# A change to a kernel

A Trainium2 kernel in Tile for eight cores. Each change is traced through the code before it is run; then its result is given, and at the end why.

## The inputs

From the reference program:

~~~python
kernel_name = 'mk_xattn_ffn_d1_seqx_r8_f7040b'
~~~

The reference program's inputs, by name, type and shape, before any split over the cores:

~~~text
x: bfloat16 [16, 128, 256]
ctx_2048: bfloat16 [16, 128, 256]
L0_xattn_Wq: bfloat16 [512, 256]
L0_xattn_Wk: bfloat16 [256, 64]
L0_xattn_Wv: bfloat16 [256, 64]
L0_xattn_Wsk: bfloat16 [256, 64]
L0_xattn_Wsv: bfloat16 [256, 64]
L0_xattn_Wo: bfloat16 [256, 256]
L0_ffn_w1: bfloat16 [1024, 256]
L0_ffn_w2: bfloat16 [256, 1024]
~~~

## The kernel

This version passes the check below. Parts that the changes do not touch are left out, as marked.

~~~python
import ml_dtypes
import numpy as np
import concourse.bass as bass
import concourse.tile as tile
from concourse import mybir
from concourse.libnrt import CoreAddress, get_dma_mask_from_physical, logical_to_physical_core_id
ACT = mybir.ActivationFunctionType
ALU = mybir.AluOpType
ENG = mybir.EngineType
BF = mybir.dt.bfloat16
F16 = mybir.dt.float16
F32 = mybir.dt.float32
AX = mybir.AxisListType
EPS = 1e-5
MAGIC = 1536.0
NEG = -1.0e30
MASKED = -3.0e4
RSQ8 = 1.0 / np.sqrt(8.0)
Q_CLIP, K_CLIP, SHIFT = 6.0, 2.375, 31.0
DEN_MIN, DEN_MAX = 1e-30, 1e34
ALL = [list(range(8))]
def input_shard_spec():
    eight = ("core_a", "core_b", "hbm")
    return {
        "x": (eight, None, None),
        "ctx_2048": (eight, None, None),
        "L0_ffn_w1": (eight, None),
        "L0_ffn_w2": (None, eight),
    }
def _bias_table():
    kk = np.arange(32)[:, None]
    qq = np.arange(32)[None, :]
    def lane(delta, window):
        ok = (delta >= 0) & (delta < window)
        return delta, ok
    main = [lane(32 + qq - kk, 64), lane(32 + qq - kk, 32), lane(qq - kk, 64), lane(qq - kk, 32)]
    extra = [lane(qq - kk, 64), lane(qq - kk, 32), lane(64 + qq - kk, 64), lane(64 + qq - kk, 64)]
    out = np.zeros((128, 8, 3, 4, 32), np.float32)
    for h in range(32):
        slope = 2.0 ** (-8.0 * h / 32)
        for t, lanes in enumerate((main, main, extra)):
            for l, (delta, ok) in enumerate(lanes):
                r = 32 * ((l + (h // 4) % 2) % 4)
                out[r : r + 32, h // 4, t, h % 4] = np.where(ok, -slope * delta - SHIFT, MASKED)
    return out.reshape(128, 3072).astype(np.float16)
def _distance_table():
    key, query = np.arange(128)[None, :], np.arange(128)[:, None]
    delta = query - key
    parts = [np.where((delta >= 0) & (delta < w), -delta, NEG) for w in (64, 32)]
    return np.concatenate(parts, axis=1).astype(np.float32)
def kernel(tc, ins, outs):
    nc = tc.nc
    out = outs[0]
    x, ctxt = ins["x"], ins["ctx_2048"]
    bias_d = nc.inline_tensor(_bias_table(), name="bias_tab")
    ident_d = nc.inline_tensor(np.eye(128, dtype=np.float32).astype(ml_dtypes.bfloat16), name="ident_tab")
    gm = np.zeros((128, 4), np.float32)
    for p in range(128):
        gm[p, (p % 32) // 8] = 1.0
# ... lines 60 to 66 left out
    ):
        def bank(shape, dtype, name, b):
            return ps_pool.tile(shape, dtype, name=name, offset=2048 * b)
        xs = cp.tile([128, 2, 256], BF, name="xs")
        cs = cp.tile([128, 2, 256], BF, name="cs")
        wq = cp.tile([128, 4, 256], BF, name="wq")
        wk = cp.tile([128, 2, 2, 64], BF, name="wk")
        wv = cp.tile([128, 2, 2, 64], BF, name="wv")
        wo = cp.tile([128, 2, 256], BF, name="wo")
        woc = cp.tile([128, 2, 257], BF, name="woc")
        ws = cp.tile([128, 2, 256], BF, name="ws")
        bt = cp.tile([128, 8, 3, 128], F16, name="bt")
        idb = cp.tile([128, 128], BF, name="idb")
        idh = cp.tile([128, 128], F16, name="idh")
        gmask = cp.tile([128, 4], BF, name="gmask")
        gmask32 = cp.tile([128, 4], F32, name="gmask32")
        qc = [cp.tile([128, 2, 128], BF, name=f"qc{b}") for b in range(2)]
        kraw = [cp.tile([128, 2, 4, 2, 32], BF, name=f"kraw{b}") for b in range(2)]
        ind = cp.tile([128, 25, 128], BF, name="ind")
        onesb = cp.tile([128, 1], BF, name="onesb")
        dn = cp.tile([128, 4, 16], F32, name="dn")
        flag = cp.tile([128, 1], F32, name="flag")
        flags = cp.tile([128, 8, 1], F32, name="flags")
        unsafe = cp.tile([128, 1], mybir.dt.int32, name="unsafe")
        mhalf = cp.tile([128, 4], F32, name="mhalf")
        ones = cp.tile([128, 128], F32, name="ones")
        warm = cp.tile([128, 512], BF, name="warm")
        dummy = cp.tile([128, 1], F32, name="dummy")
        wkx = cp.tile([128, 2, 2, 8, 4, 8], BF, name="wkx")
        vt = [cp.tile([128, 6, 8, 32], BF, name=f"vt{b}") for b in range(2)]
        atc = cp.tile([128, 2, 2, 128], BF, name="atc")
        atx = [cp.tile([128, 2, 128], BF, name=f"atx{b}") for b in range(2)]
        kt = [cp.tile([128, 2, 4, 2, 32], BF, name=f"kt{b}") for b in range(2)]
        kx = [cp.tile([128, 2, 3, 128], BF, name=f"kx{b}") for b in range(2)]
        qb = [cp.tile([128, 2, 4, 128], BF, name=f"qb{b}") for b in range(2)]
        pv = [None, None]
        ss = cp.tile([128, 2], F32, name="ss")
        rs = cp.tile([128, 8, 2], F32, name="rs")
        wt_mine = cp.tile([128, 4, 128], BF, name="wt_mine")
        wt = cp.tile([128, 8, 4, 128], BF, name="wt")
        mine = [cp.tile([128, 256], BF, name=f"mine{b}") for b in range(2)]
        ev = [cp.tile([128, 8, 256], BF, name=f"ev{b}") for b in range(2)]
        irms = cp.tile([128, 2], F32, name="irms")
        rms = cp.tile([128, 2], F32, name="rms")
        V, S, G, T = nc.vector, nc.scalar, nc.gpsimd, nc.tensor
# ... lines 112 to 115 left out
            ) as cc,
        ):
            sem_ss, sem_wt, sem_fl = cc.sems[:3]
            btv = bias_d[:, :].rearrange("p (h t c) -> p h t c", h=8, t=3)
            nc.sync.dma_start(out=xs[:], in_=x.rearrange("b t d -> t b d"))
            S.dma_start(out=cs[:], in_=ctxt.rearrange("b t d -> t b d"))
            nc.sync.dma_start(out=idb[:], in_=ident_d[:, :])
            S.dma_start(out=wk[:, 0], in_=ins["L0_xattn_Wsk"].rearrange("(k p) c -> p k c", p=128))
            nc.sync.dma_start(out=wk[:, 1], in_=ins["L0_xattn_Wk"].rearrange("(k p) c -> p k c", p=128))
            nc.sync.dma_start(out=wq[:], in_=ins["L0_xattn_Wq"].rearrange("(k p) c -> p k c", p=128))
            nc.sync.dma_start(out=gmask[:], in_=gmask_d[:, :])
            nc.sync.dma_start(out=bt[:, 0:2], in_=btv[:, 0:2])
            nc.sync.dma_start(out=ws[:, 0], in_=ins["L0_ffn_w1"][:, :])
            nc.sync.dma_start(
                out=ws[:, 1].rearrange("p (k f) -> p k f", k=2),
                in_=ins["L0_ffn_w2"].rearrange("(k p) f -> p k f", p=128),
            )
            nc.sync.dma_start(out=bt[:, 2:4], in_=btv[:, 2:4])
            nc.sync.dma_start(out=wv[:, 0], in_=ins["L0_xattn_Wsv"].rearrange("(k p) c -> p k c", p=128))
            nc.sync.dma_start(out=wv[:, 1], in_=ins["L0_xattn_Wv"].rearrange("(k p) c -> p k c", p=128))
            nc.sync.dma_start(out=bt[:, 4:8], in_=btv[:, 4:8])
            nc.sync.dma_start(out=wo[:], in_=ins["L0_xattn_Wo"].rearrange("(k p) c -> p k c", p=128))
            V.memset(warm[:].bitcast(F32), 0.0)
            V.memset(dummy[:], 0.0)
            for b in range(2):
                V.memset(vt[b][:].rearrange("p t h d -> p (t h d)").bitcast(F32), 0.0)
            S.activation(out=dummy[:], in_=dummy[:], func=ACT.Exp)
            G.memset(mhalf[:, 0:2], -0.5)
            G.memset(mhalf[:, 2:4], 0.5)
# ... lines 145 to 148 left out
            def init_v(b):
                for ty, lo, n in ((0, 0, 4), (1, 0, 4), (2, 0, 4), (3, 0, 2), (4, 3, 1), (5, 2, 1)):
                    for l in range(lo, lo + n) if n < 4 else (None,):
                        r = slice(0, 128) if l is None else slice(32 * l, 32 * l + 32)
                        G.memset(vt[b][r, ty, :, cols[ty] + 8 : cols[ty] + 9], 1.0)
            G.memset(kx[0][:], 0.0)
            init_v(0)
            G.tensor_copy(out=idh[:], in_=idb[:])
            def expand_k(s, eng):
                eng(
                    out=wkx[:, s].rearrange("p k h g d -> p (k h) g d"),
                    in_=wk[:, s].rearrange("p k (h d) -> p (k h) d", d=8).unsqueeze(2).broadcast_to([128, 16, 4, 8]),
                )
            expand_k(0, S.copy)
            def wake(n, bk):
                t = bank([128, 512], F32, f"wake{wake.n}", bk)
                wake.n += 1
                for _ in range(n):
                    T.matmul(t[:], warm[:, 0:128], warm[:], start=True, stop=True, skip_group_check=True)
            wake.n = 0
            wake(6, 2)
            mvs, rstd, xn, xc, xh = [], [], [], [], []
            for b in range(2):
                st = wp.tile([128, V.BN_STATS_DIM], F32, name=f"st{b}")
                mv = cp.tile([128, 3], F32, name=f"mv{b}")
                V.bn_stats(out=st[:], in_=xs[:, b])
                V.bn_aggr(out=mv[:, 0:2], in_=st[:])
                V.tensor_scalar(out=mv[:, 2:3], in0=mv[:, 1:2], scalar1=EPS, scalar2=None, op0=ALU.add)
                r = cp.tile([128, 1], F32, name=f"rstd{b}")
                G.tensor_tensor(out=r[:], in0=mv[:, 2:3], in1=mhalf[:, 0:1], op=ALU.pow)
                mvs.append(mv)
                rstd.append(r)
                xn.append(cp.tile([128, 256], BF, name=f"xn{b}"))
                xc.append(cp.tile([128, 257], F32, name=f"xc{b}"))
                xh.append(cp.tile([128, 2, 257], BF, name=f"xh{b}"))
                if b == 0:
                    expand_k(1, G.tensor_copy)
            G.tensor_copy(out=gmask32[:], in_=gmask[:])
            tpc = bank([128, 4, 128], BF, "tpc", 4)
            for b in range(2):
                for c in range(2):
                    T.transpose(tpc[:, 2 * b + c], cs[:, b, c * 128 : c * 128 + 128], idb[:])
            S.copy(out=atc[:].rearrange("p b k t -> p (b k) t"), in_=tpc[:])
            wake(1, 2)
            def norm(b):
                V.tensor_scalar(
                    out=xn[b][:], in0=xs[:, b], scalar1=mvs[b][:, 0:1], scalar2=rstd[b][:, 0:1], op0=ALU.subtract, op1=ALU.mult
                )
            def norm_turn(b):
                tp = bank([128, 2, 128], BF, f"tpx{b}", (5, 4)[b])
                for c in range(2):
                    T.transpose(tp[:, c], xn[b][:, c * 128 : c * 128 + 128], idb[:])
                V.tensor_copy(out=atx[b][:], in_=tp[:])
            def act(b, s, kc):
                return atc[:, b, kc] if s == 0 else atx[b][:, kc]
            kps, qps = {}, {}
            def proj_kq(b, ch):
                if b == 0 or ch == 0:
                    nch = 1 if b == 0 else 2
                    kt_ = bank([128, nch, 2, 128], F32, f"kp{b}{ch}", ((0, 4)[ch], 7)[b])
                    qt_ = bank([128, nch, 128], F32, f"qp{b}{ch}", ((1, 5)[ch], 4)[b])
                    for k in range(nch):
                        kps[b, ch + k] = kt_[:, k]
                        qps[b, ch + k] = qt_[:, k : k + 1]
                kp, qp = kps[b, ch], qps[b, ch]
                for s in range(2):
                    for kc in range(2):
                        T.matmul(
                            kp[:, s],
                            wkx[:, s, kc, 4 * ch : 4 * ch + 4].rearrange("p h g d -> p (h g d)"),
                            act(b, s, kc),
                            start=(kc == 0),
                            stop=(kc == 1),
                        )
                for kc in range(4):
                    T.matmul(
                        qp[:, 0], wq[:, kc, ch * 128 : ch * 128 + 128], act(b, kc // 2, kc % 2), start=(kc == 0), stop=(kc == 3)
                    )
            def evac_k(b, ch):
                S.activation(
                    out=kraw[b][:, ch].rearrange("p c s k -> p s c k"),
                    in_=kps[b, ch].rearrange("p s (c k) -> p s c k", k=32), func=ACT.Copy, scale=RSQ8,
                )
            def clip_k(b, ch):
                V.tensor_scalar(
                    out=kt[b][:, ch].rearrange("p c s k -> p (c s k)"), in0=kraw[b][:, ch].rearrange("p c s k -> p (c s k)"),
                    scalar1=K_CLIP, scalar2=-K_CLIP, op0=ALU.min, op1=ALU.max,
                )
            def extra_k(b, chs):
                G.tensor_copy(out=kx[b][:, chs, 0, 0:64], in_=kt[b][:, chs, 0].rearrange("p h s k -> p h (s k)"))
                G.tensor_copy(out=kx[b][:, chs, 1, 96:128], in_=kt[b][:, chs, 0, 0])
                G.tensor_copy(out=kx[b][:, chs, 2, 64:96], in_=kt[b][:, chs, 1, 0])
            def clip_q(b, ch):
                V.tensor_scalar(
                    out=qc[b][:, ch], in0=qps[b, ch][:, 0], scalar1=Q_CLIP, scalar2=-Q_CLIP, op0=ALU.min, op1=ALU.max
                )
            def mask_q(b, ch, n=4):
                V.tensor_tensor(
                    out=qb[b][:, ch, 0:n],
                    in0=qc[b][:, ch].unsqueeze(1).broadcast_to([128, n, 128]),
                    in1=gmask[:, 0:n].unsqueeze(2).broadcast_to([128, n, 128]),
                    op=ALU.mult,
                )
                for g in range(n, 4):
                    S.activation(out=qb[b][:, ch, g], in_=qc[b][:, ch], func=ACT.Copy, scale=gmask32[:, g : g + 1])
            def mark(out, x, c, eng):
                eng.tensor_scalar(out=out[0], in0=x, scalar1=c, scalar2=0.0, op0=ALU.is_ge, op1=ALU.add)
                eng.tensor_scalar(out=out[1], in0=x, scalar1=-c, scalar2=0.0, op0=ALU.is_le, op1=ALU.add)
            def mark_q(b, eng):
                o = ind[:, 12 * b : 12 * b + 4].rearrange("p (e c) q -> p e (c q)", e=2)
                mark((o[:, 0], o[:, 1]), qc[b][:].rearrange("p c q -> p (c q)"), 0.99 * Q_CLIP, eng)
            def mark_k(b, eng):
                o = ind[:, 12 * b + 4 : 12 * b + 12].rearrange("p (e c) q -> p e (c q)", e=2)
                mark((o[:, 0], o[:, 1]), kt[b][:].rearrange("p h c s k -> p (h c s k)"), 0.99 * K_CLIP, eng)
            def mark_den():
                d = dn[:].rearrange("p b h -> p (b h)")
                G.tensor_scalar(out=ind[:, 24, 0:64], in0=d, scalar1=DEN_MIN, scalar2=0.0, op0=ALU.is_lt, op1=ALU.add)
                G.tensor_scalar(out=ind[:, 24, 64:128], in0=d, scalar1=DEN_MAX, scalar2=0.0, op0=ALU.is_gt, op1=ALU.add)
            counts = []
            def count(lo, hi, bk):
                if lo == 0:
                    counts.append(bank([128, 1], F32, "count", bk))
                for c in range(lo, hi):
                    T.matmul(
                        counts[0][:], ind[:, c], onesb[:], start=(c == 0), stop=(c == 24), skip_group_check=True
                    )
            def flag_set():
                V.tensor_scalar(out=flag[:], in0=counts[0][:], scalar1=0.5, scalar2=None, op0=ALU.is_ge)
            def flag_share():
                inc = cc.remote_dma_broadcast_einops(flags[:], flag[:], remote_sem=sem_fl, repeat="R p f -> S p R f")
                cc.wait_inc(sem_fl, inc, acquire=[flags[:]])
            def flag_total():
                st_flag.append(bank([128, 8], F32, "flagsum", 0))
                T.matmul(st_flag[0][:], ones[:], flags[:, :, 0], start=True, stop=True)
            st_flag = []
            def flag_read():
                V.tensor_reduce(out=unsafe[:], in_=st_flag[0][:], axis=AX.X, op=ALU.max)
            vps = {}
            def proj_v(b):
                vps[b] = vp = bank([128, 4, 64], F32, f"vp{b}", 5 - b)
                for i in range(4):
                    lanes = ((0, i), (1, i), (0, i + 1), (1, i + 1)) if i < 3 else ((0, 0), (1, 0), (0, 1), (0, 0))
                    for kc in range(2):
                        for l, (s, c) in enumerate(lanes):
                            T.matmul(
                                vp[32 * l : 32 * l + 32, i],
                                act(b, s, kc)[:, 32 * c : 32 * c + 32],
                                wv[:, s, kc],
                                start=(kc == 0),
                                stop=(kc == 1),
                                tile_position=(0, 32 * l),
                                skip_group_check=True,
                            )
            def evac_v(b):
                vp = vps[b]
                V.tensor_copy(
                    out=vt[b][:, 0:3:2, :, 16:24], in_=vp[:, 0:3:2].rearrange("p i (h d) -> p i h d", d=8)
                )
                V.tensor_copy(out=vt[b][:, 1, :, 0:8], in_=vp[:, 1].rearrange("p (h d) -> p h d", d=8))
                for ty, l, n in ((3, 0, 2), (4, 3, 1), (5, 2, 1)):
                    r = slice(32 * l, 32 * l + 32 * n)
                    V.tensor_copy(
                        out=vt[b][r, ty, :, cols[ty] : cols[ty] + 8], in_=vp[r, 3].rearrange("p (h d) -> p h d", d=8)
                    )
            pes = {}
            def scores(u):
                b, ch, jp = u // 4, (u // 2) % 2, u % 2
                ps = bank([128, 2, 512], F32, f"sc{u}", (2, 0)[u % 2])
                for jj in range(2):
                    hk = ch * 4 + jp * 2 + jj
                    for l in range(4):
                        k = 32 * ((l + jj) % 4)
                        src = bt[k : k + 32, hk]
                        T.matmul(
                            ps[32 * l : 32 * l + 32, jj],
                            idh[k : k + 32, k : k + 32],
                            bass.AP(src.tensor, src.offset, [src.ap[0], [128, 2], [128, 2], [1, 128]]),
                            start=True, stop=False, skip_group_check=True, tile_position=(k, 32 * l),
                        )
                for t in range(3):
                    for jj in range(2):
                        j = jp * 2 + jj
                        r = slice(32 * j, 32 * j + 32)
                        i = t + 1
                        T.matmul(
                            ps[:, jj, 128 * t : 128 * t + 128],
                            kt[b][r, ch, t : t + 2].rearrange("p c s k -> p (c s k)"),
                            qb[b][r, ch, :, 32 * i : 32 * i + 32],
                            start=False, stop=False, skip_group_check=True, tile_position=(32 * j, 0),
                        )
                for t, i in enumerate((0, 2, 3)):
                    for jj in range(2):
                        j = jp * 2 + jj
                        r = slice(32 * j, 32 * j + 32)
                        T.matmul(
                            ps[:, jj, 384:512],
                            kx[b][r, ch, t],
                            qb[b][r, ch, :, 32 * i : 32 * i + 32],
                            start=False, stop=(t == 2), skip_group_check=True, tile_position=(32 * j, 0),
                        )
                scps[u] = ps
                if u < 7:
                    exps(u)
            scps = {}
            def exps(u):
                ps = scps[u]
                pe = pp.tile([128, 2, 4, 128], BF, name="pe")
                S.activation(
                    out=pe[:].rearrange("p a b c -> p (a b c)"), in_=ps[:].rearrange("p a b -> p (a b)"), func=ACT.Exp
                )
                pes[u] = pe
            def values(u0):
                b, ch = u0 // 4, (u0 // 2) % 2
                pvt = pv[ch]
                for t in (0, 3, 1, 2, 4, 5):
                    for j in range(4):
                        T.matmul(
                            pvt[32 * j : 32 * j + 32, blocks[t] // 2].rearrange("p g q -> p (g q)"),
                            vt[b][:, t, ch * 4 + j],
                            pes[u0 + j // 2][:, j % 2, min(t, 3)],
                            start=(t in (0, 1)), stop=(t in (3, 5)), skip_group_check=True, tile_position=(0, 32 * j),
                        )
            ots = {}
            heads = {}
            def heads_a(b, ch):
                tq = wp.tile([128, 2, 4, 2, 16], F32, name="tq")
                V.transpose(
                    out=tq[:].rearrange("p t g s d -> p (t g s d)"), in_=pv[ch][:].rearrange("p t g q -> p (t g q)")
                )
                heads[b, ch] = [tq]
            def heads_b(b, ch):
                rc = wp.tile([128, 2, 2, 4, 1], F32, name="rc")
                den = dn[:, 2 * b + ch]
                V.tensor_scalar(
                    out=den.rearrange("p (t s g) -> p t s g", t=2, s=2),
                    in0=heads[b, ch][0][:, :, :, :, 8].rearrange("p t g s -> p t s g"),
                    scalar1=1e-37, scalar2=None, op0=ALU.max,
                )
                V.reciprocal(out=rc[:].rearrange("p t s g o -> p (t s g o)"), in_=den)
                heads[b, ch].append(rc)
            def heads_c(b, ch, eng=V):
                tq, rc = heads[b, ch]
                on = wp.tile([128, 2, 2, 4, 8], BF, name="on")
                for t in range(2):
                    eng.tensor_tensor(
                        out=on[:, t], in0=tq[:, t, :, :, 0:8].rearrange("p g s d -> p s g d"),
                        in1=rc[:, t].broadcast_to([128, 2, 4, 8]), op=ALU.mult,
                    )
                heads[b, ch].append(on)
            def heads_d(b, ch):
                ot = wp.tile([128, 128], BF, name=f"ot{ch}")
                V.transpose(out=ot[:], in_=heads[b, ch][2][:].rearrange("p t s g d -> p (t s g d)"))
                ots[b, ch] = ot
            def weights_sumsq():
                sq = wp.tile([128, 256], BF, name="sq")
                for w in range(2):
                    V.tensor_tensor_reduce(
                        out=sq[:], in0=ws[:, w], in1=ws[:, w], scale=1.0, scalar=0.0, op0=ALU.mult, op1=ALU.add,
                        accum_out=ss[:, w : w + 1],
                    )
            def weights_gather():
                inc = cc.remote_dma_broadcast_einops(rs[:], ss[:], remote_sem=sem_ss, repeat="R p f -> S p R f")
                cc.wait_inc(sem_ss, inc, acquire=[rs[:]])
            ms = cp.tile([128, 2], F32, name="ms")
            tot = cp.tile([128, 2], F32, name="tot")
            def weights_sum():
                V.tensor_reduce(out=tot[:], in_=rs[:].rearrange("p r w -> p w r"), axis=AX.X, op=ALU.add)
            def weights_scale():
                tp = bank([128, 2], F32, "wtot", 6)
                T.matmul(tp[:], ones[:], tot[:], start=True, stop=True)
                V.tensor_scalar(out=ms[:], in0=tp[:], scalar1=1.0 / (1024 * 256), scalar2=EPS, op0=ALU.mult, op1=ALU.max)
                G.tensor_tensor(out=rms[:], in0=ms[:], in1=mhalf[:, 0:2], op=ALU.pow)
            wf = cp.tile([128, 4, 128], F16, name="wf")
            def weights_quant():
                for w in range(2):
                    G.tensor_scalar(
                        out=wf[:, 2 * w : 2 * w + 2].rearrange("p a b -> p (a b)"), in0=ws[:, w],
                        scalar1=rms[:, w : w + 1], scalar2=MAGIC, op0=ALU.mult, op1=ALU.add,
                    )
            def inverse_rms():
                G.tensor_tensor(out=irms[:], in0=ms[:], in1=mhalf[:, 2:4], op=ALU.pow)
            def weights_turn():
                wtr.append(bank([128, 4, 128], F16, "wtr", 5))
                for c in range(4):
                    T.transpose(wtr[0][:, c], wf[:, c], idh[:])
            wtr = []
            def weights_clip():
                tp = wtr[0]
                wc = wp.tile([128, 4, 128], F16, name="wc")
                V.tensor_scalar(out=wc[:], in0=tp[:], scalar1=MAGIC + 1.0, scalar2=MAGIC - 1.0, op0=ALU.min, op1=ALU.max)
                wtr.append(wc)
            def weights_share():
                wc = wtr[1]
                V.tensor_scalar(out=wt_mine[:], in0=wc[:], scalar1=-MAGIC, scalar2=None, op0=ALU.add)
                inc = cc.remote_dma_broadcast_einops(
                    wt[:].rearrange("p r c f -> p r (c f)"), wt_mine[:].rearrange("p c f -> p (c f)"),
                    remote_sem=sem_wt, repeat="R p f -> S p R f",
                )
                cc.wait_inc(sem_wt, inc, acquire=[wt[:]])
            wsum = cp.tile([128, 2], F32, name="wsum")
            def sum_wo():
                V.tensor_reduce(out=wsum[:], in_=wo[:], axis=AX.X, op=ALU.add)
            def center_wo():
                wneg = wp.tile([128, 2], F32, name="wneg")
                G.tensor_scalar(out=wneg[:], in0=wsum[:], scalar1=-1.0 / 256.0, scalar2=0.0, op0=ALU.mult, op1=ALU.add)
                for c in range(2):
                    G.tensor_scalar(
                        out=woc[:, c, 0:256], in0=wo[:, c], scalar1=wneg[:, c : c + 1], scalar2=1.0, op0=ALU.add, op1=ALU.mult
                    )
                    G.tensor_scalar(
                        out=woc[:, c, 256:257], in0=wneg[:, c : c + 1], scalar1=-1.0, scalar2=0.0, op0=ALU.mult, op1=ALU.add
                    )
            def center_x(b):
                nm = wp.tile([128, 1], F32, name="nm")
                G.tensor_scalar(out=nm[:], in0=mvs[b][:, 0:1], scalar1=-1.0, scalar2=0.0, op0=ALU.mult, op1=ALU.add)
                G.tensor_copy(out=xc[b][:, 256:257], in_=mvs[b][:, 0:1])
                G.tensor_scalar(out=xc[b][:, 0:256], in0=xs[:, b], scalar1=nm[:], scalar2=1.0, op0=ALU.add, op1=ALU.mult)
                G.tensor_copy(out=xh[b][:, 0], in_=xc[b][:])
            def center_low(b):
                G.tensor_tensor(out=xh[b][:, 1], in0=xc[b][:], in1=xh[b][:, 0], op=ALU.subtract)
            st = [dict(), dict()]
            def project_x(b, bk):
                st[b]["yp"] = yp = bank([128, 257], F32, f"yp{b}", bk)
                for k in range(2):
                    T.matmul(yp[:], idb[:], xh[b][:, k], start=(k == 0), stop=False)
            def project(b):
                for ch in range(2):
                    T.matmul(st[b]["yp"][:], ots[b, ch][:], woc[:, ch], start=False, stop=(ch == 1))
            def row_max(b):
                st[b]["c"] = c = st[b]["yp"][:, 0:256]
                st[b]["sc"] = sc = wp.tile([128, 4], F32, name="scal")
                V.tensor_reduce(out=sc[:, 0:1], in_=c, axis=AX.X, op=ALU.max, apply_absolute_value=True)
            def row_scale(b):
                sc = st[b]["sc"]
                V.tensor_scalar(
                    out=sc[:, 1:2], in0=sc[:, 0:1], scalar1=float(EPS * np.sqrt(EPS)), scalar2=1.0 / 127.0, op0=ALU.max, op1=ALU.mult
                )
            def row_quant(b):
                sc = st[b]["sc"]
                st[b]["uq"] = uq = wp.tile([128, 256], F16, name="uq")
                V.reciprocal(out=sc[:, 2:3], in_=sc[:, 1:2])
                V.tensor_scalar(out=uq[:], in0=st[b]["c"], scalar1=sc[:, 2:3], scalar2=MAGIC, op0=ALU.mult, op1=ALU.add)
            def row_square(b):
                vs = wp.tile([128, 1], F32, name="vs")
                jk = wp.tile([128, 256], BF, name="jkv")
                S.activation(out=jk[:], in_=st[b]["c"], func=ACT.Square, accum_out=vs[:])
                st[b]["vs"] = vs
            def row_std(b):
                vs = st[b]["vs"]
                hs = wp.tile([128, 4], F32, name="hs")
                G.tensor_scalar(out=hs[:, 1:2], in0=vs[:], scalar1=1.0 / 256.0, scalar2=EPS, op0=ALU.mult, op1=ALU.add)
                G.tensor_tensor(out=hs[:, 2:3], in0=hs[:, 1:2], in1=mhalf[:, 0:1], op=ALU.pow)
                G.tensor_tensor(out=hs[:, 0:1], in0=st[b]["sc"][:, 1:2], in1=irms[:, 0:1], op=ALU.mult)
                G.tensor_tensor(out=hs[:, 3:4], in0=hs[:, 0:1], in1=hs[:, 2:3], op=ALU.mult)
                st[b]["hs"] = hs
            def row_keep(b):
                m1 = wp.tile([128, 1], F32, name="m1")
                S.copy(out=m1[:], in_=st[b]["yp"][:, 256:257])
                st[b]["x1"] = x1 = wp.tile([128, 256], F32, name="x1")
                S.activation(out=x1[:], in_=st[b]["c"], func=ACT.Identity, bias=m1[:])
            def turn(b, bk):
                st[b]["tp"] = tp = bank([128, 2, 128], F16, f"tpu{b}", bk)
                for k in range(2):
                    T.transpose(tp[:, k], st[b]["uq"][:, k * 128 : k * 128 + 128], idh[:])
            def turn_evac(b, eng):
                st[b]["uqt"] = uqt = wp.tile([128, 2, 128], BF, name="uqt")
                if eng is V:
                    V.tensor_scalar(out=uqt[:], in0=st[b]["tp"][:], scalar1=-MAGIC, scalar2=None, op0=ALU.add)
                else:
                    S.activation(out=uqt[:], in_=st[b]["tp"][:], func=ACT.Copy, bias=-MAGIC)
            def ffn_b(b, bk):
                uqt = st[b]["uqt"]
                st[b]["hp"] = []
                for hf in range(2):
                    hp = bank([128, 512], F32, f"hp{b}{hf}", bk[hf])
                    for c in range(2):
                        T.matmul(hp[:], uqt[:, c], wt[:, 4 * hf : 4 * hf + 4, c], start=(c == 0), stop=(c == 1))
                    st[b]["hp"].append(hp)
            def gelu(b):
                hg = wp.tile([128, 1024], F32, name="hg")
                for hf in range(2):
                    S.activation(
                        out=hg[:, 512 * hf : 512 * hf + 512], in_=st[b]["hp"][hf][:], func=ACT.Gelu, scale=st[b]["hs"][:, 3:4]
                    )
                st[b]["hg"] = hg
            def absmax_a(b, hf, eng=V):
                if hf == 0:
                    st[b]["hm"] = wp.tile([128, 3], F32, name="hm")
                eng.tensor_reduce(
                    out=st[b]["hm"][:, hf : hf + 1], in_=st[b]["hg"][:, 512 * hf : 512 * hf + 512], axis=AX.X, op=ALU.max,
                    apply_absolute_value=True,
                )
            def absmax_b(b, between=()):
                between = list(between)
                hm = st[b]["hm"]
                st[b]["s2"] = s2 = wp.tile([128, 3], F32, name="s2")
# ... lines 545 to 551 left out
            def requant(b, parts):
                hg, s2 = st[b]["hg"], st[b]["s2"]
                st[b]["hq"] = hq = wp.tile([128, 1024], F16, name="hq")
# ... lines 555 to 562 left out
            def turn_h(b, bk):
                tps = []
                for hf in range(2):
                    tp = bank([128, 4, 128], F16, f"tph{b}{hf}", bk[hf])
                    for f in range(4):
                        T.transpose(tp[:, f], st[b]["hq"][:, (4 * hf + f) * 128 : (4 * hf + f) * 128 + 128], idh[:])
                    tps.append(tp)
                st[b]["tps"] = tps
            def hq_evac(b, engs):
                st[b]["hqt"] = hqt = wp.tile([128, 8, 128], BF, name="hqt")
                for hf in range(2):
                    if engs[hf] is V:
                        V.tensor_scalar(
                            out=hqt[:, 4 * hf : 4 * hf + 4], in0=st[b]["tps"][hf][:], scalar1=-MAGIC, scalar2=None, op0=ALU.add
                        )
                    else:
                        S.activation(out=hqt[:, 4 * hf : 4 * hf + 4], in_=st[b]["tps"][hf][:], func=ACT.Copy, bias=-MAGIC)
            def ffn_c(b, bk):
                st[b]["fp"] = fp = bank([128, 256], F32, f"fp{b}", bk)
                for f in range(8):
                    T.matmul(fp[:], st[b]["hqt"][:, f], wt[:, f, 2:4], start=(f == 0), stop=(f == 7))
            def result(b):
                V.scalar_tensor_tensor(
                    out=mine[b][:], in0=st[b]["fp"][:], scalar=st[b]["s2"][:, 2:3], in1=st[b]["x1"][:], op0=ALU.mult, op1=ALU.add
                )
            ov = out.rearrange("(r b) t d -> b t r d", r=8)
            def send(b):
                near, far = cc.sems[3 + 2 * b : 5 + 2 * b]
                for arm in tc.SwitchCoreId([ENG.Pool, ENG.SP], n=256):
# ... lines 592 to 594 left out
                    if rank:
                        root = CoreAddress.from_physical(cores[0])
                        cc.remote_dma(
                            ev[b][:, rank], mine[b][:], remote_sem=near if rank < 4 else far, pid=root.pnc, routing_id=root.rid,
                            dma_engine_mask=masks[rank],
                        )
                    else:
                        nc.sync.dma_start(out=ov[b][:, 0], in_=mine[b][:])
                        for sem, lo, hi in ((near, 1, 4), (far, 4, 8)):
                            cc.wait_inc(sem, sum(bin(m).count("1") for m in masks[lo:hi]), acquire=[ev[b][:, lo:hi]])
                            nc.sync.dma_start(out=ov[b][:, lo:hi], in_=ev[b][:, lo:hi])
            norm(0)
            norm_turn(0)
            proj_kq(0, 0)
            evac_k(0, 0)
            clip_q(0, 0)
            clip_k(0, 0)
            mask_q(0, 0, 2)
            extra_k(0, slice(0, 1))
            proj_kq(0, 1)
            evac_k(0, 1)
            clip_q(0, 1)
            clip_k(0, 1)
            mask_q(0, 1)
            extra_k(0, slice(1, 2))
            scores(0)
            center_x(0)
            norm(1)
            weights_sumsq()
            weights_gather()
            center_low(0)
            scores(1)
            norm_turn(1)
            G.memset(kx[1][:], 0.0)
            proj_v(0)
            scores(2)
            evac_v(0)
            weights_sum()
            proj_kq(1, 0)
            proj_kq(1, 1)
            evac_k(1, 0)
            evac_k(1, 1)
            weights_scale()
            weights_quant()
            sum_wo()
            clip_q(1, 0)
            clip_k(1, 0)
            mask_q(1, 0)
            clip_q(1, 1)
            clip_k(1, 1)
            mask_q(1, 1)
            mark_q(0, V)
            mark_k(0, V)
            extra_k(1, slice(0, 2))
            inverse_rms()
            center_wo()
            pv[0] = bank([128, 2, 4, 32], F32, "pv0", 6)
            pv[1] = bank([128, 2, 4, 32], F32, "pv1", 7)
            scores(3)
            values(0)
            weights_turn()
            heads_a(0, 0)
            weights_clip()
# ... lines 658 to 660 left out
            center_x(1)
            center_low(1)
            heads_c(0, 0)
            scores(4)
            values(2)
            heads_d(0, 0)
            scores(5)
            heads_a(0, 1)
            heads_b(0, 1)
            mark_q(1, V)
            heads_c(0, 1)
            heads_d(0, 1)
            proj_v(1)
            scores(6)
            evac_v(1)
            mark_k(1, G)
            project_x(0, 5)
            project(0)
            scores(7)
            exps(7)
            row_max(0)
# ... lines 682 to 684 left out
            row_std(0)
            S.activation(out=dummy[:], in_=dummy[:], func=ACT.Gelu)
            values(4)
            turn(0, 4)
            heads_a(1, 0)
            turn_evac(0, V)
            heads_b(1, 0)
            heads_c(1, 0)
            values(6)
            project_x(1, 1)
            heads_a(1, 1)
# ... lines 696 to 737 left out
        def attend_exactly(sp, b, dist):
            qs = sp.tile([128, 2, 4, 128], BF, name="qs")
            vs = sp.tile([128, 2, 64], BF, name="vs_rows")
            oh = sp.tile([128, 256], BF, name="oh")
# ... lines 742 to 756 left out
            for h in range(32):
# ... lines 758 to 764 left out
                t = sp.tile([128, 256], F32, name="t_rows")
# ... lines 766 to 769 left out
                m = sp.tile([128, 4], F32, name="m_rows")
                V.tensor_reduce(out=m[:, 0:1], in_=t[:], axis=AX.X, op=ALU.max)
                V.tensor_scalar(out=m[:, 1:2], in0=m[:, 0:1], scalar1=-1.0, scalar2=None, op0=ALU.mult)
                p = sp.tile([128, 256], BF, name="p_rows")
# ... lines 774 to 778 left out
                pt = sp.tile([128, 2, 128], BF, name="pt")
# ... lines 780 to 785 left out
            for ch in range(2):
                tp = bank([128, 128], BF, "ot_rows", 5)
                T.transpose(tp[:], oh[:, 128 * ch : 128 * ch + 128], idb[:])
                ots[b, ch] = sp.tile([128, 128], BF, name=f"ot_rows{ch}")
                V.tensor_copy(out=ots[b, ch][:], in_=tp[:])
        need = nc.values_load(unsafe[0:1, 0:1], min_val=0, max_val=128)
        with tc.If(need > 0, preferred_fallthrough_block=False):
            with tc.sbuf_pool(name="exact", bufs=2) as sp:
                dist = sp.tile([128, 256], F32, name="dist")
# ... lines 795 to 825 left out
~~~

## The check

Each version is built for the chip and then run in the instruction-level simulator with its race detector on. The run must end, and the outputs must be finite and agree with the reference within bounds. A version can fail by a data race, a semaphore race, a deadlock, NaN or inf, wrong values, a read of memory that it has not written, or a refusal by the build. The simulator fills memory that was never written with NaN and refuses most reads of bytes that still belong to an earlier tile. Tile gives a tile its slot at its first write; tiles of one tag take their slots in the order in which the code first writes them, while other ready work may be reordered; a deadlock over slots is found when the kernel is built.

## Change 1, to the kernel above

~~~diff
--- before.py
+++ after.py
@@ -97,7 +97,6 @@
         atc = cp.tile([128, 2, 2, 128], BF, name="atc")
         atx = [cp.tile([128, 2, 128], BF, name=f"atx{b}") for b in range(2)]
         kt = [cp.tile([128, 2, 4, 2, 32], BF, name=f"kt{b}") for b in range(2)]
-        kx = [cp.tile([128, 2, 3, 128], BF, name=f"kx{b}") for b in range(2)]
         qb = [cp.tile([128, 2, 4, 128], BF, name=f"qb{b}") for b in range(2)]
         pv = [None, None]
         ss = cp.tile([128, 2], F32, name="ss")
@@ -151,14 +150,13 @@
                     for l in range(lo, lo + n) if n < 4 else (None,):
                         r = slice(0, 128) if l is None else slice(32 * l, 32 * l + 32)
                         G.memset(vt[b][r, ty, :, cols[ty] + 8 : cols[ty] + 9], 1.0)
-            G.memset(kx[0][:], 0.0)
             init_v(0)
-            G.tensor_copy(out=idh[:], in_=idb[:])
             def expand_k(s, eng):
                 eng(
                     out=wkx[:, s].rearrange("p k h g d -> p (k h) g d"),
                     in_=wk[:, s].rearrange("p k (h d) -> p (k h) d", d=8).unsqueeze(2).broadcast_to([128, 16, 4, 8]),
                 )
+            S.copy(out=idh[:], in_=idb[:])
             expand_k(0, S.copy)
             def wake(n, bk):
                 t = bank([128, 512], F32, f"wake{wake.n}", bk)
@@ -194,35 +192,38 @@
                 V.tensor_scalar(
                     out=xn[b][:], in0=xs[:, b], scalar1=mvs[b][:, 0:1], scalar2=rstd[b][:, 0:1], op0=ALU.subtract, op1=ALU.mult
                 )
-            def norm_turn(b):
-                tp = bank([128, 2, 128], BF, f"tpx{b}", (5, 4)[b])
+            turned = {}
+            def norm_turn_a(b):
+                turned[b] = bank([128, 2, 128], BF, f"tpx{b}", (2, 5)[b])
                 for c in range(2):
-                    T.transpose(tp[:, c], xn[b][:, c * 128 : c * 128 + 128], idb[:])
-                V.tensor_copy(out=atx[b][:], in_=tp[:])
+                    T.transpose(turned[b][:, c], xn[b][:, c * 128 : c * 128 + 128], idb[:])
+            def norm_turn_b(b, eng):
+                eng(out=atx[b][:], in_=turned[b][:])
             def act(b, s, kc):
                 return atc[:, b, kc] if s == 0 else atx[b][:, kc]
             kps, qps = {}, {}
-            def proj_kq(b, ch):
-                if b == 0 or ch == 0:
-                    nch = 1 if b == 0 else 2
-                    kt_ = bank([128, nch, 2, 128], F32, f"kp{b}{ch}", ((0, 4)[ch], 7)[b])
-                    qt_ = bank([128, nch, 128], F32, f"qp{b}{ch}", ((1, 5)[ch], 4)[b])
-                    for k in range(nch):
-                        kps[b, ch + k] = kt_[:, k]
-                        qps[b, ch + k] = qt_[:, k : k + 1]
+            kbanks = [bank([128, 1, 2, 128], F32, "kp00", 0), None]
+            qbanks = [bank([128, 1, 128], F32, "qp00", 1), None]
+            kbanks[1] = bank([128, 3, 128], F32, "kq01", 4)
+            kps[0, 0], qps[0, 0] = kbanks[0][:, 0], qbanks[0][:, 0:1]
+            kps[0, 1], qps[0, 1] = kbanks[1][:, 0:2], kbanks[1][:, 2:3]
+            kp1 = bank([128, 2, 2, 128], F32, "kp1", 7)
+            qp1 = bank([128, 2, 128], F32, "qp1", 6)
+            for ch in range(2):
+                kps[1, ch], qps[1, ch] = kp1[:, ch], qp1[:, ch : ch + 1]
+            def proj_kq(b, ch, s):
                 kp, qp = kps[b, ch], qps[b, ch]
-                for s in range(2):
-                    for kc in range(2):
-                        T.matmul(
-                            kp[:, s],
-                            wkx[:, s, kc, 4 * ch : 4 * ch + 4].rearrange("p h g d -> p (h g d)"),
-                            act(b, s, kc),
-                            start=(kc == 0),
-                            stop=(kc == 1),
-                        )
-                for kc in range(4):
+                for kc in range(2):
                     T.matmul(
-                        qp[:, 0], wq[:, kc, ch * 128 : ch * 128 + 128], act(b, kc // 2, kc % 2), start=(kc == 0), stop=(kc == 3)
+                        kp[:, s],
+                        wkx[:, s, kc, 4 * ch : 4 * ch + 4].rearrange("p h g d -> p (h g d)"),
+                        act(b, s, kc),
+                        start=(kc == 0), stop=(kc == 1), skip_group_check=True,
+                    )
+                for kc in range(2):
+                    T.matmul(
+                        qp[:, 0], wq[:, 2 * s + kc, ch * 128 : ch * 128 + 128], act(b, s, kc),
+                        start=(s == 0 and kc == 0), stop=(s == 1 and kc == 1), skip_group_check=True,
                     )
             def evac_k(b, ch):
                 S.activation(
@@ -234,10 +235,6 @@
                     out=kt[b][:, ch].rearrange("p c s k -> p (c s k)"), in0=kraw[b][:, ch].rearrange("p c s k -> p (c s k)"),
                     scalar1=K_CLIP, scalar2=-K_CLIP, op0=ALU.min, op1=ALU.max,
                 )
-            def extra_k(b, chs):
-                G.tensor_copy(out=kx[b][:, chs, 0, 0:64], in_=kt[b][:, chs, 0].rearrange("p h s k -> p h (s k)"))
-                G.tensor_copy(out=kx[b][:, chs, 1, 96:128], in_=kt[b][:, chs, 0, 0])
-                G.tensor_copy(out=kx[b][:, chs, 2, 64:96], in_=kt[b][:, chs, 1, 0])
             def clip_q(b, ch):
                 V.tensor_scalar(
                     out=qc[b][:, ch], in0=qps[b, ch][:, 0], scalar1=Q_CLIP, scalar2=-Q_CLIP, op0=ALU.min, op1=ALU.max
@@ -250,7 +247,9 @@
                     op=ALU.mult,
                 )
                 for g in range(n, 4):
-                    S.activation(out=qb[b][:, ch, g], in_=qc[b][:, ch], func=ACT.Copy, scale=gmask32[:, g : g + 1])
+                    G.tensor_scalar(
+                        out=qb[b][:, ch, g], in0=qc[b][:, ch], scalar1=gmask32[:, g : g + 1], scalar2=0.0, op0=ALU.mult, op1=ALU.add
+                    )
             def mark(out, x, c, eng):
                 eng.tensor_scalar(out=out[0], in0=x, scalar1=c, scalar2=0.0, op0=ALU.is_ge, op1=ALU.add)
                 eng.tensor_scalar(out=out[1], in0=x, scalar1=-c, scalar2=0.0, op0=ALU.is_le, op1=ALU.add)
@@ -262,8 +261,8 @@
                 mark((o[:, 0], o[:, 1]), kt[b][:].rearrange("p h c s k -> p (h c s k)"), 0.99 * K_CLIP, eng)
             def mark_den():
                 d = dn[:].rearrange("p b h -> p (b h)")
-                G.tensor_scalar(out=ind[:, 24, 0:64], in0=d, scalar1=DEN_MIN, scalar2=0.0, op0=ALU.is_lt, op1=ALU.add)
-                G.tensor_scalar(out=ind[:, 24, 64:128], in0=d, scalar1=DEN_MAX, scalar2=0.0, op0=ALU.is_gt, op1=ALU.add)
+                V.tensor_scalar(out=ind[:, 24, 0:64], in0=d, scalar1=DEN_MIN, scalar2=0.0, op0=ALU.is_lt, op1=ALU.add)
+                V.tensor_scalar(out=ind[:, 24, 64:128], in0=d, scalar1=DEN_MAX, scalar2=0.0, op0=ALU.is_gt, op1=ALU.add)
             counts = []
             def count(lo, hi, bk):
                 if lo == 0:
@@ -285,7 +284,7 @@
                 V.tensor_reduce(out=unsafe[:], in_=st_flag[0][:], axis=AX.X, op=ALU.max)
             vps = {}
             def proj_v(b):
-                vps[b] = vp = bank([128, 4, 64], F32, f"vp{b}", 5 - b)
+                vps[b] = vp = bank([128, 4, 64], F32, f"vp{b}", 4)
                 for i in range(4):
                     lanes = ((0, i), (1, i), (0, i + 1), (1, i + 1)) if i < 3 else ((0, 0), (1, 0), (0, 1), (0, 0))
                     for kc in range(2):
@@ -334,17 +333,17 @@
                             ps[:, jj, 128 * t : 128 * t + 128],
                             kt[b][r, ch, t : t + 2].rearrange("p c s k -> p (c s k)"),
                             qb[b][r, ch, :, 32 * i : 32 * i + 32],
-                            start=False, stop=False, skip_group_check=True, tile_position=(32 * j, 0),
+                            start=False, stop=True, skip_group_check=True, tile_position=(32 * j, 0),
                         )
-                for t, i in enumerate((0, 2, 3)):
+                for l, n, c, i in ((0, 2, 0, 0), (3, 1, 0, 2), (2, 1, 1, 3)):
                     for jj in range(2):
                         j = jp * 2 + jj
                         r = slice(32 * j, 32 * j + 32)
                         T.matmul(
-                            ps[:, jj, 384:512],
-                            kx[b][r, ch, t],
+                            ps[32 * l : 32 * l + 32 * n, jj, 384:512],
+                            kt[b][r, ch, c, 0:n].rearrange("p s k -> p (s k)"),
                             qb[b][r, ch, :, 32 * i : 32 * i + 32],
-                            start=False, stop=(t == 2), skip_group_check=True, tile_position=(32 * j, 0),
+                            start=False, stop=True, skip_group_check=True, tile_position=(32 * j, 32 * l),
                         )
                 scps[u] = ps
                 if u < 7:
@@ -414,7 +413,7 @@
             def weights_sum():
                 V.tensor_reduce(out=tot[:], in_=rs[:].rearrange("p r w -> p w r"), axis=AX.X, op=ALU.add)
             def weights_scale():
-                tp = bank([128, 2], F32, "wtot", 6)
+                tp = bank([128, 2], F32, "wtot", 5)
                 T.matmul(tp[:], ones[:], tot[:], start=True, stop=True)
                 V.tensor_scalar(out=ms[:], in0=tp[:], scalar1=1.0 / (1024 * 256), scalar2=EPS, op0=ALU.mult, op1=ALU.max)
                 G.tensor_tensor(out=rms[:], in0=ms[:], in1=mhalf[:, 0:2], op=ALU.pow)
@@ -604,54 +603,57 @@
                             cc.wait_inc(sem, sum(bin(m).count("1") for m in masks[lo:hi]), acquire=[ev[b][:, lo:hi]])
                             nc.sync.dma_start(out=ov[b][:, lo:hi], in_=ev[b][:, lo:hi])
             norm(0)
-            norm_turn(0)
-            proj_kq(0, 0)
+            norm_turn_a(0)
+            norm_turn_b(0, V.tensor_copy)
+            norm(1)
+            proj_kq(0, 0, 0)
+            proj_kq(0, 1, 0)
+            proj_kq(0, 0, 1)
+            proj_kq(0, 1, 1)
+            norm_turn_a(1)
+            proj_kq(1, 0, 0)
+            proj_kq(1, 1, 0)
             evac_k(0, 0)
             clip_q(0, 0)
             clip_k(0, 0)
-            mask_q(0, 0, 2)
-            extra_k(0, slice(0, 1))
-            proj_kq(0, 1)
+            mask_q(0, 0, 3)
             evac_k(0, 1)
             clip_q(0, 1)
+            norm_turn_b(1, S.copy)
             clip_k(0, 1)
-            mask_q(0, 1)
-            extra_k(0, slice(1, 2))
+            mask_q(0, 1, 3)
             scores(0)
+            scores(1)
             center_x(0)
-            norm(1)
             weights_sumsq()
             weights_gather()
             center_low(0)
-            scores(1)
-            norm_turn(1)
-            G.memset(kx[1][:], 0.0)
+            proj_kq(1, 0, 1)
+            proj_kq(1, 1, 1)
+            evac_k(1, 0)
+            clip_q(1, 0)
+            clip_k(1, 0)
+            mask_q(1, 0, 2)
+            scores(2)
             proj_v(0)
-            scores(2)
             evac_v(0)
+            evac_k(1, 1)
+            clip_q(1, 1)
+            clip_k(1, 1)
+            mask_q(1, 1, 2)
+            scores(3)
+            pv[0] = bank([128, 2, 4, 32], F32, "pv0", 6)
+            pv[1] = bank([128, 2, 4, 32], F32, "pv1", 7)
+            values(0)
             weights_sum()
-            proj_kq(1, 0)
-            proj_kq(1, 1)
-            evac_k(1, 0)
-            evac_k(1, 1)
             weights_scale()
             weights_quant()
             sum_wo()
-            clip_q(1, 0)
-            clip_k(1, 0)
-            mask_q(1, 0)
-            clip_q(1, 1)
-            clip_k(1, 1)
-            mask_q(1, 1)
+            inverse_rms()
+            center_wo()
+            scores(4)
             mark_q(0, V)
             mark_k(0, V)
-            extra_k(1, slice(0, 2))
-            inverse_rms()
-            center_wo()
-            pv[0] = bank([128, 2, 4, 32], F32, "pv0", 6)
-            pv[1] = bank([128, 2, 4, 32], F32, "pv1", 7)
-            scores(3)
-            values(0)
             weights_turn()
             heads_a(0, 0)
             weights_clip()
@@ -668,12 +670,12 @@
             heads_a(0, 1)
             heads_b(0, 1)
             mark_q(1, V)
+            mark_k(1, V)
             heads_c(0, 1)
             heads_d(0, 1)
             proj_v(1)
             scores(6)
             evac_v(1)
-            mark_k(1, G)
             project_x(0, 5)
             project(0)
             scores(7)
~~~

### Trace

1. Hunks in order.
 - `kx` is dropped: SBUF tiles, its memset and `extra_k`.
 - `idh` is now written by `S.copy` rather than by G.
 - `norm_turn` splits in two; `tpx0` goes to bank 2, `tpx1` to bank 5.
 - `proj_kq` gains an `s` argument. `kp00` is in bank 0, `qp00` in bank 1, one tile `kq01` [128,3,128] in bank 4, `kp1` in bank 7, `qp1` in bank 6.
 - `mask_q` sends its remaining lanes to G. `mark_den` moves to V.
 - `proj_v` always uses bank 4.
 - The extra scores read `kt` and write partial quadrants.
 - `wtot` moves to bank 5.
 - The call order changes; `scores(4)` is added, and `mark_k(1, V)` moves.

2. Removing `kx`. Does any printed line still read it? The extra loop now reads `kt[b][r, ch, c, 0:n]`, and `G.memset(kx[1][:], 0.0)` is gone from the call list. Old `kx` slot 0 held chunk 0, both s, in columns 0..63. Slot 1 held chunk 0, s=0, in 96..127. Slot 2 held chunk 1, s=0, in 64..95. The new tuples (0,2,0,0), (3,1,0,2), (2,1,1,3) write partitions 0..63, 96..127 and 64..95 with the same keys and the same queries. The dropped zero columns added nothing. The mapping is equal.

3. Do those partial writes meet set bits? The bias matmuls with `start=True` cover every quadrant l of bank jj over columns 0..511, and each call clears only its own quadrant. They set the bits in all four quadrants, and the later writes have `start=False`, so they add. For M=64 at column 0 the `tile_position` is (32j, 0), for M=32 it is (32j, 96) or (32j, 64), matching the output start partitions. Row tile j stays paired with bank jj within one unit, and the bias matmuls precede as they did. This gives no new wrong sum.

4. `idh` by ScalarE: `S.copy(out=idh[:], in_=idb[:])` is SBUF to SBUF, from BF to F16, and the values 0 and 1 are exact. Its first reader is `scores(0)`, after it in the code, so Tile orders the two.

5. G lanes in `mask_q`: operands are `qc`, `gmask32` and `qb`, all SBUF. `gmask32` is written by `G.tensor_copy` before any call. With n=3, V writes g=0..2 and G writes g=3; with n=2, G writes 2 and 3. All four lanes are covered. `mark_den` on V reads SBUF `dn` only. These are legal.

6. Bank reuse.
 - Bank 2 holds the wake tiles, then `tpx0` (last read by `norm_turn_b(0, ...)`), then `sc0`.
 - Bank 4 holds `tpc`, `kq01` (read by `evac_k(0,1)` and `clip_q(0,1)`), then `vp0`, whose first write follows those reads.
 - Bank 5 holds `tpx1`, `wtot`, `wtr`.
 - Banks 6 and 7 hold `qp1` and `kp1` until `clip_q(1,1)` and `evac_k(1,1)`; `pv[0]` is first written in `values(0)` and `pv[1]` in `values(2)`, after them.
 - Banks 0 and 1: `kp00` and `qp00` are read before `scores(1)`.
 Each earlier tile's last reader is coded before the next tile's first write.

7. Accumulation in `proj_kq`. The s halves are now separate calls, so a `qp` group stays open between them. Which other `start=True` matmuls fall in its bank meanwhile? Start with (0,0). `qp00` is alone in bank 1. Call s=0 gives kc=0 `start=True`, then kc=1 adds; call s=1 gives two adds. `kp00` sits in bank 0. Each `kp[:, s]` group is two adjacent matmuls, so the start for s=1 clears only bits of a finished group, and data stay. (0,0) is right.

8. Now (0,1), with `kps[0, 1], qps[0, 1] = kbanks[1][:, 0:2], kbanks[1][:, 2:3]`. Columns 0..255 are kp and 256..383 are qp, 1536 bytes in the one bank 4.
 - `proj_kq(0, 1, 0)`: kp[:,0] kc=0 start clears the bank's bits and overwrites; kc=1 adds. Then qp kc=0 has `start=(s == 0 and kc == 0)` true: it clears the bits, writes columns 256..383 and sets them. kc=1 adds, so qp holds the context half.
 - `proj_kq(0, 1, 1)`: kp[:,1] kc=0 has `start=(kc == 0)` true. M is 128, so the zero region is all four quadrants of bank 4. By the Trainium skill's PSUM page, `first_mm` clears the bits of the whole 2 KiB bank over the written quadrants, whatever columns are written. The bits of columns 256..383 become clear, with their data kept. kc=1 adds into kp[:,1].
 - qp then runs with s=1, kc=0 and `start=False`. Its bits are clear, so it overwrites. kc=1 adds.
 Final qp is only `wq[:, 2]` and `wq[:, 3]` against `atx[0]`; the products of `wq[:, 0]` and `wq[:, 1]` with `atc` are lost.

9. Can an order or a check save this? The matmuls of one tile run on TensorE, and that page says matmuls start and complete in program order. The writes to the bank are coded in this order, and accesses to one bank of one tile keep it. `skip_group_check=True` stands on both calls, so a group check is waived. No other matmul restores the lost sum.

10. The same question for b=1. `kp1` fills bank 7 with adjacent pairs, which is harmless. `qp1` holds ch 0 in columns 0..127 and ch 1 in 128..255 of bank 6. `proj_kq(1, 0, 0)` starts ch 0 and adds. `proj_kq(1, 1, 0)` starts ch 1, which clears the bits of ch 0. `proj_kq(1, 0, 1)` then writes ch 0 with `start=False` onto clear bits and overwrites: the context half of q is lost there too. ch 1 keeps its bits, since no further start comes in bank 6, and is right.

11. Followed on: `clip_q` copies these finite but incomplete q into `qc`, then `qb`, then the scores of units 2, 3 (b=0, ch 1) and 4, 5 (b=1, ch 0). Half of the query projection is missing for half of the heads, so the softmax weights change, then `on`, `project`, x1 and the FFN. The values stay finite: the q are clipped to 6, and partial sums are smaller in spread. The exact path depends on `unsafe`, which counts clipped q and k and bad denominators; a lost partial sum does not raise it as such. `attend_exactly` is partly left out and is not relied on.

12. The added `scores(4)`. The later `scores(4)` after `heads_c(0, 0)` is not removed by the diff, so unit 4 runs twice. The second run takes a new bank 2 tile and a new `pe`, and `pes[4]` is replaced by equal data. The first `pe` has a writer and no reader, so it releases after its write. The `bufs` of `pp` is in omitted lines. `values(0)`, which frees units 0 and 1, precedes the first copy, and `values(2)` waits on no later `pe`, so no cycle of slots shows.

13. Ranking. The cleared written-bits in bank 4 and bank 6 are certain on every schedule and silent: finite wrong q in two of four (b, ch) blocks. Nothing printed earlier stops the build or the run; the duplicate `scores(4)` only costs time. The forecast is finite wrong values; the remaining doubt is whether the bounds are wide enough to hide a lost half of the query projection.

Verdict before the run: it gives wrong values (chance of passing: 6 in 100).

### Result

The version failed with a data race.

~~~text
concourse.bass_interp.WorkerRaceCondition: Worker process crashed during simulation: 1 (exit code 1), 2 (exit code 1), 3 (exit code 1), 4 (exit code 1), 5 (exit code 1), 6 (exit code 1), 7 (exit code 1), 8 (exit code 1)
Worker 1 raised bass_rust.PsumBankConflict: PSUM bank conflict (core 0): PE WRITE(sc0_281) and the earlier PE WRITE(sc0_281) both use PSUM bank 2, partitions 96-127, and nothing orders them: the earlier instruction is PE instruction #86 and engine PE is only synchronized with PE instructions through #50. PSUM collision: two Tensor Engine matmuls from different row tiles (stationary operands at SBUF partitions 96 and 0, tiling mode 32x32) write the same PSUM bank quadrant (partitions 96-127 and 96-127) without ordering. The PE array runs different row tiles of one tiling mode concurrently; on t [cut]
Prior Instruction I-285 :  PE Matmult out=[dt.float32@sc0_281_set+98304:[[1024, 32], [1, 512]]] in=[dt.float16@bt_114_set+294912:[[3072, 32], [128, 2], [1, 256]], dt.float16@idh_116_set+12384:[[128, 32], [1, 32]]] start_tensor_calc=True stop_tensor_calc=False tile_size=(32, 32) tile_position=(96, 96) ldweights=False  layer=timed_kernel
Current Instruction I-298 :  PE Matmult out=[dt.float32@sc0_281_set+98688:[[1024, 32], [1, 128]]] in=[dt.bfloat16@qb0_141_set+64:[[1024, 32], [128, 4], [1, 32]], dt.bfloat16@kt0_139_set:[[512, 32], [1, 32]]] start_tensor_calc=False stop_tensor_calc=True tile_size=(32, 32) tile_position=(0, 96) ldweights=False  layer=timed_kernel
Prior Instruction Traceback:
File "kernel.py", line 625, in kernel
scores(0)
File "kernel.py", line 321, in scores
T.matmul(
~~~

## Trying a fix

The message names two matmuls of `scores(0)` in bank 2, partitions 96-127. I-285 is the bias matmul of `jj=0`, `l=3`, whose `k = 32 * ((l + jj) % 4)` gives row tile 96; I-298 is the extra matmul of `j=0`, `l=3`, row tile 0. The cut message calls both mode 32x32. The change set this off with `tile_position=(32 * j, 32 * l)` on a 32-column output; the old extras were 128 columns wide. One repair is to have one row tile per bank quadrant within a mode. Narrow extras must stay at row 32j, so the bias moves: table rows `32 * l` and one full-array identity matmul per bank, which covers every unit. Steps 8 and 10 rightly found a second fault: starts in banks 4 and 6 clear open q sums. There only the bank's first matmul may start.

~~~diff
--- before.py
+++ after.py
@@ -41,5 +41,5 @@
         for t, lanes in enumerate((main, main, extra)):
             for l, (delta, ok) in enumerate(lanes):
-                r = 32 * ((l + (h // 4) % 2) % 4)
+                r = 32 * l
                 out[r : r + 32, h // 4, t, h % 4] = np.where(ok, -slope * delta - SHIFT, MASKED)
     return out.reshape(128, 3072).astype(np.float16)
@@ -219,10 +219,10 @@
                         wkx[:, s, kc, 4 * ch : 4 * ch + 4].rearrange("p h g d -> p (h g d)"),
                         act(b, s, kc),
-                        start=(kc == 0), stop=(kc == 1), skip_group_check=True,
+                        start=(kc == 0 and (s == 0 or (b, ch) != (0, 1))), stop=(kc == 1), skip_group_check=True,
                     )
                 for kc in range(2):
                     T.matmul(
                         qp[:, 0], wq[:, 2 * s + kc, ch * 128 : ch * 128 + 128], act(b, s, kc),
-                        start=(s == 0 and kc == 0), stop=(s == 1 and kc == 1), skip_group_check=True,
+                        start=(s == 0 and kc == 0 and ch == 0), stop=(s == 1 and kc == 1), skip_group_check=True,
                     )
             def evac_k(b, ch):
@@ -316,13 +316,11 @@
                 for jj in range(2):
                     hk = ch * 4 + jp * 2 + jj
-                    for l in range(4):
-                        k = 32 * ((l + jj) % 4)
-                        src = bt[k : k + 32, hk]
-                        T.matmul(
-                            ps[32 * l : 32 * l + 32, jj],
-                            idh[k : k + 32, k : k + 32],
-                            bass.AP(src.tensor, src.offset, [src.ap[0], [128, 2], [128, 2], [1, 128]]),
-                            start=True, stop=False, skip_group_check=True, tile_position=(k, 32 * l),
-                        )
+                    src = bt[:, hk]
+                    T.matmul(
+                        ps[:, jj],
+                        idh[:],
+                        bass.AP(src.tensor, src.offset, [src.ap[0], [128, 2], [128, 2], [1, 128]]),
+                        start=True, stop=False, skip_group_check=True,
+                    )
                 for t in range(3):
                     for jj in range(2):
~~~

The bias becomes a 128x128 matmul with the same sums, and each bank then sees only row tile 32j in every narrower mode. In banks 4 and 6 one start clears the bits; later groups overwrite once and then add. The detector may object to the full-array mode beside row tiles. This seems less likely than a pass. Chance of passing: 77 in 100.

The patched version passed the check.

The run bears out the patch as a whole; neither of its two repairs was tested alone, and the patched version was not run on a chip. It cures the bias pair and keeps the narrow extras, giving up the four narrow bias matmuls per bank. Extras 128 partitions wide would also part the modes, but undo that part of the change. "There only the bank's first matmul may start" is too strict: a start is barred only while another sum is open in the same quadrants of that bank.

## Why change 1 failed

The deciding rule stands in the message and on the Trainium skill's PSUM page: matmuls from different row tiles of one tiling mode must not write one bank quadrant unordered, and software has to see to it. Before the change the same bias line was safe beside extras that covered 128 output partitions, likely because that is another tiling mode.

The second fault, found by the trace, falls under the zero-region rule: a start while another sum is open in the same bank and quadrants makes that sum's next matmul overwrite. No failing run reached a comparison, so no run shows it alone.

On a chip the page measures an error for overlapping pairs; whether these two, with twelve matmuls between, would overlap is not run.

The trace in hindsight. Step 3 looked at the right matmuls and closed wrongly: "Row tile j stays paired with bank jj within one unit, and the bias matmuls precede as they did." The bias row tile was k, not 32j. The step noted the new output widths and positions for the written bits, but never compared row tiles within a tiling mode. The two `tile_position` arguments, set beside the row-tile rule, would have shown the pair.

Step 9's program order concerns the full-height projections; it closes nothing here. Step 13's "Nothing printed earlier stops the build or the run" is false.

Steps 8 and 10 hold by the zero-region rule, but the run stopped before any values were compared. The patched version lets neither `kp[:, 1]` in bank 4 nor chunk 1 of `qp1` in bank 6 start. The second `scores(4)` of step 12 is still there, and the patched version passed with it.

To carry over. When a change alters a matmul's tiling mode, tile position or bank, compare its row tile with that of every other matmul of the same mode writing the same PSUM bank and quadrant, since TensorE program order does not cover different row tiles.
